# A change to a kernel

A Trainium2 kernel in Tile for eight cores. Each change is traced through the code before it is run; then its result is given, and at the end why.

## The inputs

From the reference program:

~~~python
kernel_name = 'mk_seq_postln_d1_jaxref_r8_ab09dc'
~~~

The reference program's inputs, by name, type and shape, before any split over the cores:

~~~text
L0_attn_hidden_states: bfloat16 [16, 512, 128]
L0_attn_Wq: bfloat16 [128, 128]
L0_attn_Wk: bfloat16 [128, 128]
L0_attn_Wv: bfloat16 [128, 128]
L0_attn_Wb: bfloat16 [128, 16]
L0_attn_Wo: bfloat16 [128, 128]
L0_attn_ln1: bfloat16 [128]
L0_attn_ln2: bfloat16 [128]
L0_attn_Wg: bfloat16 [128, 512]
L0_attn_Wu: bfloat16 [128, 512]
L0_attn_Wd: bfloat16 [512, 128]
L0_ffn_weight_fp8: bfloat16 [128, 128]
L0_ffn_bias: bfloat16 [128]
L0_ffn_input_scale: bfloat16 [1]
L0_ffn_weight_scale: bfloat16 [1]
~~~

## The kernel

This version passes the check below.

~~~python
import ml_dtypes
import numpy as np
from concourse import mybir
import concourse.bass as bass
OP = mybir.AluOpType
AF = mybir.ActivationFunctionType
AX = mybir.AxisListType
PE, ACT, DVE, POOL = (getattr(mybir.EngineType, n) for n in ("PE", "Activation", "DVE", "Pool"))
BF = mybir.dt.bfloat16
FH = mybir.dt.float16
F32 = mybir.dt.float32
I32 = mybir.dt.int32
NB = 2
T = 16
C = 64
CB_ = 32
POFF = [sum((15 - r) * C for r in range(s)) for s in range(16)]
QOFF = [sum(2 * (16 - 2 * r) * C for r in range(s)) for s in range(9)]
PN = 120 * C
QN = 144 * C
def input_shard_spec():
    return {"L0_attn_hidden_states": (("core_a", "core_b", "hbm"), None, None)}
def _consts():
    p = np.arange(128)
    eye = np.eye(128, dtype=np.float32)
    blk = (p[:, None] // 8 == p[None, :] // 8).astype(np.float32)
    i4 = (p[:, None] % 32 == np.arange(32)[None, :]).astype(np.float32)
    sm = ((p[:, None] // 8) % 4 == np.arange(32)[None, :] // 8).astype(np.float32)
    pm = (p[:, None] // 32 == np.arange(128)[None, :] // 32).astype(np.float32)
    cm = (p[:, None] % 8 == np.arange(8)[None, :]).astype(np.float32)
    ck = np.repeat(cm, 128, axis=1)
    qm = (p[:, None] // 32 == np.arange(4)[None, :]).astype(np.float32)
    first = np.concatenate([eye, blk, i4, sm, pm, -eye], 1)
    return first.astype(ml_dtypes.bfloat16), ck.astype(ml_dtypes.bfloat16), np.concatenate([cm, qm], 1)
def kernel(tc, ins, outs):
    nc = tc.nc
    ve, sc, pe, gp, sy = nc.vector, nc.scalar, nc.tensor, nc.gpsimd, nc.sync
    i = {k.replace("L0_", ""): v for k, v in ins.items()}
    cmat, cmask, cvec = _consts()
    cmat_d, cmask_d, cvec_d = (nc.inline_tensor(a, name=n) for a, n in ((cmat, "cmat"), (cmask, "cmask"), (cvec, "cvec")))
    with tc.sbuf_pool(name="sb", bufs=1) as sb, tc.sbuf_pool(name="wk", bufs=2) as wk, \
            tc.psum_pool(name="mm", bufs=4) as pmm, tc.psum_pool(name="big", bufs=1) as pbig:
        def tl(name, shape, dt=FH, tag=None):
            return sb.tile(shape, dt, name=name, tag=tag or name)
        def mm(dt=F32):
            return pmm.tile([128, 512], dt, name="mm", tag="mm")
        def bank(k, shape):
            return pbig.tile(shape, F32, name="big", tag=f"big{k}")
        x = tl("x", [128, 2, NB, 2, 128], BF)
        xv = i["attn_hidden_states"].rearrange("b (h p j) d -> b p h (j d)", h=2, j=2)
        xo = lambda b: x[:, :, b].rearrange("p h j d -> p h (j d)")
        sy.dma_start(out=xo(0), in_=xv[0])
        sc.dma_start(out=xo(1), in_=xv[1])
        CB = tl("CB", [128, cmat.shape[1]], BF)
        gp.dma_start(out=CB[:], in_=cmat_d[:, :])
        def load(name, shape, src, eng, dt=BF):
            t = tl(name, shape, dt)
            eng.dma_start(out=t[:], in_=src)
            return t
        wk_ = load("wk_", [128, 128], i["attn_Wk"][:, :], sy)
        ln1 = load("ln1", [128, 1], i["attn_ln1"][:].unsqueeze(1), gp)
        wq = load("wq", [128, 128], i["attn_Wq"][:, :], sy)
        wb = load("wb", [128, 16], i["attn_Wb"][:, :], gp)
        wv = load("wv", [128, 128], i["attn_Wv"][:, :], sy)
        CV = load("CV", [128, 12], cvec_d[:, :], sy, F32)
        CK = load("CK", [128, 1024], cmask_d[:, :], sy)
        ln2 = load("ln2", [128, 1], i["attn_ln2"][:].unsqueeze(1), sy)
        wo = load("wo", [128, 128], i["attn_Wo"][:, :], sy)
        wg = load("wg", [128, 512], i["attn_Wg"][:, :], sy)
        wu = load("wu", [128, 512], i["attn_Wu"][:, :], sy)
        wd = load("wd", [128, 4, 128], i["attn_Wd"].rearrange("(j p) d -> p j d", p=128), sy)
        w8 = load("w8", [128, 128], i["ffn_weight_fp8"][:, :], sy)
        bias = load("bias", [128, 128], i["ffn_bias"][:].unsqueeze(0).to_broadcast([128, 128]), sy)
        isc = load("isc", [128, 1], i["ffn_input_scale"][:].unsqueeze(0).to_broadcast([128, 1]), sy)
        wsc = load("wsc", [128, 1], i["ffn_weight_scale"][:].unsqueeze(0).to_broadcast([128, 1]), sy)
        def const(name, v, n=1):
            t = tl(name, [128, n], F32)
            ve.memset(t[:], v)
            return t
        eps6, half, warm = const("eps6", 1e-6), const("half", -0.5, 4), const("warm", 0.0)
        sc.activation(warm[:], eps6[:], AF.Sqrt)
        hot = tl("hot", [128, 512], BF)
        ve.memset(hot[:], 0.0)
        spin = mm()
        for _ in range(10):
            pe.matmul(spin[:], lhsT=hot[:, :128], rhs=hot[:], start=True, stop=True)
        l1f, l2f, isf, iinv, osc = (tl(n, [128, 1], F32) for n in ("l1f", "l2f", "isf", "iinv", "osc"))
        CH = tl("CH", [128, 576])
        ve.tensor_copy(CH[:], CB[:])
        CKH = tl("CKH", [128, 8, 128])
        idh, oneh, i4h, smh = CH[:, 0:128], CH[:, 128:256], CH[:, 256:288], CH[:, 288:320]
        padm, nidh = CH[:, 320:448].rearrange("p (g k) -> p g k", g=4), CH[:, 448:576]
        idb, oneb = CB[:, 0:128], CB[:, 128:256]
        ve.tensor_copy(l1f[:], ln1[:])
        wbx = tl("wbx", [128, 16, 8], BF)
        w8T = tl("w8T", [128, 128], BF)
        def late_params():
            gp.tensor_copy(CKH[:].rearrange("p c d -> p (c d)"), CK[:])
            ve.tensor_copy(l2f[:], ln2[:])
            ve.tensor_copy(isf[:], isc[:])
            ve.reciprocal(iinv[:], isf[:])
            ve.tensor_tensor(osc[:], isf[:], wsc[:], OP.mult)
            pw = mm(BF)
            pe.transpose(pw[:, 0:128], w8[:], idb)
            sc.copy(w8T[:], pw[:, 0:128])
        def rsqrt(out, v, eps, scale, n, name):
            u = tl(name, [128, n], F32)
            ve.tensor_scalar(u[:], v, scale, eps, OP.mult, OP.add)
            gp.tensor_tensor(out, u[:], half[:, :n], OP.pow)
        fl = lambda a: a.rearrange("p t c -> p (t c)")
        part = lambda a, b: a.rearrange("p t (h b c) -> p b t h c", h=2, b=NB)[:, b]
        own = lambda a: a.rearrange("p (t h c) -> p t h c", t=T, h=2)
        X, K = tl("X", [128, T, 3, C]), tl("K", [128, T, C])
        vs, nb_ = tl("vs", [128, T, C], tag="s0"), tl("nb", [128, T, C], tag="s1")
        nk, r2k, rq = tl("nk", [128, T, C], tag="s2"), tl("r2k", [128, T, C], F32, tag="s3"), tl("rq", [128, T, C])
        V, c_ = tl("V", [128, T, C], tag="s4"), tl("c", [128, T, C], F32)
        PK, GK = tl("PK", [128, PN], tag="PK"), tl("GK", [128, PN], tag="GK")
        PQ, GQ = tl("PQ", [128, QN], tag="PQ"), tl("GQ", [128, QN])
        for k in range(8):
            o = QOFF[k] + (16 - 2 * k) * C
            gp.memset(PQ[:, o:o + C], 0.0)
        ss, r1 = tl("ss", [128, 4, NB], F32), tl("r1", [128, 4, NB], F32)
        last = {}
        def squares(b):
            for j in range(4):
                xj = x[:, j // 2, b, j % 2, :]
                sqx = wk.tile([128, 128], BF, name="sqx")
                sc.activation(sqx[:], xj, AF.Square, accum_out=ss[:, j, b:b + 1])
            sc.activation(r1[:, :, b], ss[:, :, b], AF.Sqrt, bias=eps6[:], scale=1.0 / 128)
            ve.reciprocal(r1[:, :, b], r1[:, :, b])
        def front(b):
            xh = tl(f"xh{b}", [128, 4, 128])
            pt = mm(FH)
            xt = tl(f"xt{b}", [128, T, CB_])
            for h in range(2):
                for j in (2 * h, 2 * h + 1):
                    ve.tensor_scalar(xh[:, j, :], x[:, h, b, j % 2, :], r1[:, j, b:b + 1], None, OP.mult)
                    pe.transpose(pt[:, 128 * j:128 * j + 128], xh[:, j, :], idh)
                ve.tensor_scalar(xt[:, :, 16 * h:16 * h + 16].rearrange("p (q j) c -> p j c q", j=2),
                                 pt[:, 256 * h:256 * h + 256].rearrange("p (j c q) -> p j c q", j=2, q=8),
                                 l1f[:], None, OP.mult)
            yield
            def proj(w, o, f, sc_=1.0):
                p = mm()
                pe.matmul(p[:], lhsT=w, rhs=fl(xt[:]), start=True, stop=True)
                sc.activation(o, own(p[:]), f, scale=sc_)
            def norm(s_):
                sq = wk.tile([128, 512], BF, name="sq", tag="sq")
                ve.tensor_tensor(own(sq[:]), s_, s_, OP.mult)
                p = mm()
                pe.matmul(p[:], lhsT=oneb, rhs=sq[:], start=True, stop=True)
                rt = wk.tile([128, 512], F32, name="rt", tag=f"rt{b}")
                sc.activation(rt[:], p[:], AF.Ln, bias=eps6[:])
                return rt
            proj(wk_[:], part(K[:], b), AF.Silu)
            yield
            proj(wq[:], part(X[:, :, 2, :], b), AF.Silu)
            yield
            proj(wv[:], part(vs[:], b), AF.Silu)
            yield
            th = tl(f"th{b}", [128, 512])
            proj(wbx[:].rearrange("p h d -> p (h d)"), own(th[:]), AF.Tanh, 0.5)
            last[b] = ve.tensor_scalar(part(nb_[:], b), own(th[:]), -0.5, -0.5, OP.mult, OP.add)
            yield
            rtk = norm(part(K[:], b))
            yield
            rtq = norm(part(X[:, :, 2, :], b))
            yield
            sc.activation(part(r2k[:], b), own(rtk[:]), AF.Exp, scale=-1.0)
            yield
            sc.activation(part(nk[:], b), own(rtk[:]), AF.Exp, scale=0.5)
            yield
            sc.activation(part(rq[:], b), own(rtq[:]), AF.Exp, scale=-0.5)
            yield
        def pk_row(r, eng):
            m = 15 - r
            eng.tensor_tensor(PK[:, POFF[r]:POFF[r] + m * C].rearrange("p (t c) -> p t c", c=C), K[:, r + 1:, :],
                              K[:, r, :].unsqueeze(1).to_broadcast([128, m, C]), OP.mult)
        def gram(P, G, k):
            p = mm()
            pe.matmul(p[:], lhsT=oneh, rhs=P[:, k:k + 512], start=True, stop=True)
            sc.copy(G[:, k:k + 512], p[:])
        def pq_row(r):
            m = T - r
            o = QOFF[r // 2] + (r % 2) * (m + 2) * C
            gp.tensor_tensor(PQ[:, o:o + m * C].rearrange("p (t c) -> p t c", c=C), X[:, r:, 2, :],
                             K[:, r, :].unsqueeze(1).to_broadcast([128, m, C]), OP.mult)
        def by_tokens(o, src, j0, n):
            kj = wk.tile([128, 4, T, 8], FH, name="kj")
            ve.tensor_copy(kj[:, :n], src[:, :, 8 * j0:8 * (j0 + n)].rearrange("p t (j c) -> p j t c", c=8))
            pt = mm(FH)
            for j in range(n):
                pe.transpose(pt[:, 128 * j:128 * j + 128], kj[:, j].rearrange("p t c -> p (t c)"), idh)
            sc.copy(o[:, j0:j0 + n].rearrange("p j d -> p (j d)"), pt[:, :128 * n])
        kt, km = tl("kt", [128, 8, 128]), tl("km", [128, 8, 8, 128])
        def mask_k(c, h):
            ve.tensor_scalar(km[:, 4 * h:4 * h + 4, c, :], kt[:, 4 * h:4 * h + 4], CV[:, c:c + 1], None, OP.mult)
        def init():
            for k in range(2):
                ts = slice(8 * k, 8 * k + 8)
                a = bank(k, [128, 8, 2, C])
                acc.append(a)
                ve.tensor_tensor(V[:, ts], vs[:, ts], nk[:, ts], OP.mult)
                for q in range(2):
                    t4 = slice(8 * k + 4 * q, 8 * k + 4 * q + 4)
                    pe.matmul(a[:, 4 * q:4 * q + 4, 0, :], lhsT=nidh, rhs=V[:, t4], start=True, stop=True)
                    pe.matmul(a[:, 4 * q:4 * q + 4, 1, :], lhsT=idh, rhs=K[:, t4], start=False, stop=True, skip_group_check=True)
                ve.tensor_tensor(c_[:, ts], nb_[:, ts], r2k[:, ts], OP.mult)
        acc = []
        fill = [(c, h) for h in range(2) for c in range(8)]
        def solve():
            gk, gq = 2 * 512, 0
            for r in range(T):
                n = 15 - r
                ve.tensor_tensor(X[:, r, 0:2, :], acc[r // 8][:, r % 8],
                                 c_[:, r, :].unsqueeze(1).to_broadcast([128, 2, C]), OP.mult)
                if r == T - 1:
                    break
                g = GK[:, POFF[r]:POFF[r] + n * C].rearrange("p (t c) -> p t c", c=C)
                tm = tl(f"tm{r}_", [128, n, 2, C], tag=f"tm{r % 2}_")
                def prod(lo, hi):
                    ve.tensor_tensor(tm[:, lo:hi], g[:, lo:hi].unsqueeze(2).to_broadcast([128, hi - lo, 2, C]),
                                     X[:, r, 0:2, :].unsqueeze(1).to_broadcast([128, hi - lo, 2, C]), OP.mult)
                def add(t0, t1):
                    pe.matmul(acc[t0 // 8][:, t0 % 8:t0 % 8 + t1 - t0], lhsT=idh, rhs=tm[:, t0 - r - 1:t1 - r - 1],
                              start=False, stop=True, skip_group_check=True)
                prod(0, 1)
                add(r + 1, r + 2)
                if n > 1:
                    prod(1, n)
                    cuts = sorted({r + 2, 4, 8, 12, 16} & set(range(r + 2, 17)))
                    for t0, t1 in zip(cuts[:-1], cuts[1:]):
                        add(t0, t1)
                while gk < PN and gk < POFF[min(r + 3, 15)]:
                    gram(PK, GK, gk)
                    gk += 512
                if r >= 4:
                    for _ in range(2):
                        if gq < QN:
                            gram(PQ, GQ, gq)
                            gq += 512
                for _ in range(0 if r < 2 else 1 if r < 6 else 2):
                    if fill:
                        mask_k(*fill.pop(0))
        wt, ut, um = tl("wt", [128, 8, 128]), tl("ut", [128, 8, 128]), tl("um", [128, 8, 8, 128])
        S4 = tl("S4", [128, C, 32])
        ap, sf = tl("ap", [128, C, 4, 32], tag="PK"), tl("sf", [128, C, 4, 32], tag="GK")
        sp = []
        def mask_u(j, eng):
            eng.tensor_tensor(um[:, j], ut[:, j, :].unsqueeze(1).to_broadcast([128, 8, 128]), CKH[:], OP.mult)
        def block(j, split=False):
            p = mm()
            for g in range(4):
                o, gs = p[32 * g:32 * g + 32, :256], slice(32 * g, 32 * g + 32)
                pe.matmul(o, lhsT=wt[:, j, gs], rhs=km[:, j, :, gs], start=True, stop=True,
                          tile_position=(0, 32 * g), skip_group_check=True)
                pe.matmul(o, lhsT=CH[:, gs], rhs=i4h.unsqueeze(1).to_broadcast([128, 8, 32]), start=False, stop=True,
                          tile_position=(0, 32 * g), skip_group_check=True)
            for g in range(4):
                gs = slice(32 * g, 32 * g + 32)
                pe.matmul(sp[j // 4][gs, 8 * (j % 4):8 * (j % 4) + 8, :], lhsT=kt[:, j, gs], rhs=um[:, j, :, gs],
                          start=(j % 2 == 0), stop=True, tile_position=(0, 32 * g), skip_group_check=True)
            for g in range(4):
                o, i_ = ap[:, 8 * j:8 * j + 8, g, :], p[:, :256].rearrange("p (c k) -> p c k", k=32)
                if split and g > 1:
                    ve.tensor_scalar(o, i_, CV[:, 8 + g:9 + g], None, OP.mult)
                else:
                    sc.activation(o, i_, AF.Copy, scale=CV[:, 8 + g:9 + g])
        at = lambda b, c: 32 * (c // 16) + 16 * b + c % 16
        def pad(b, c, eng):
            k = at(b, c)
            eng.tensor_tensor(sf[:, k:k + 4], S4[:, k:k + 4, :].unsqueeze(2).to_broadcast([128, 4, 4, 32]),
                              padm.unsqueeze(1).to_broadcast([128, 4, 4, 32]), OP.mult)
        def chain(b):
            for c in range(CB_ - 1):
                k, k1 = at(b, c), at(b, c + 1)
                with tc.high_priority():
                    if c:
                        pe.matmul(sp[c // 16][:, k % 32, :], lhsT=ap[:, k].rearrange("p g k -> p (g k)"), rhs=S4[:, k, :],
                                  start=False, stop=True, skip_group_check=True)
                    ve.tensor_tensor(S4[:, k1, :], sp[c // 16][:, k % 32, :], smh, OP.mult)
                if c % 4 == 3:
                    pad(b, c - 3, ve)
                yield
        ov = outs[0].rearrange("(r b) (h p j) d -> h b p r (j d)", b=NB, h=2, j=2)
        def tail(hh):
            cs = slice(32 * hh, 32 * hh + 32)
            if hh:
                for b in range(NB):
                    pad(b, 28, ve)
            ou = bank(hh, [128, NB, 2, T, 16])
            for b in range(NB):
                k = 32 * hh + 16 * b
                pe.matmul(ou[:, b, 0], lhsT=idh, rhs=X[:, :, 0, k:k + 16], start=True, stop=True)
            for c in range(16):
                for b in range(NB):
                    k = 32 * hh + 16 * b + c
                    pe.matmul(ou[:, b, :, :, c].rearrange("p k t -> p t k"), lhsT=sf[:, k].rearrange("p g k -> p (g k)"),
                              rhs=X[:, :, 1:3, k], start=False, stop=True, skip_group_check=True)
                if c % 4 == 3:
                    yield
            U = wk.tile([128, T, 32], FH, name="U")
            sc.copy(U[:].rearrange("p t (b c) -> p b t c", b=NB), ou[:, :, 0])
            yield
            for k in range(8):
                m = T - 2 * k
                pr = wk.tile([128, 2, m, 32], FH, name="pr")
                g = GQ[:, QOFF[k]:QOFF[k + 1]].rearrange("p (e t c) -> p e t c", e=2, c=C)
                ve.tensor_tensor(pr[:], g[:, :, :, cs], U[:, 2 * k:2 * k + 2, :].unsqueeze(2).to_broadcast([128, 2, m, 32]), OP.mult)
                for b in range(NB):
                    for e in range(2):
                        pe.matmul(ou[:, b, 1, 2 * k + e:], lhsT=idh, rhs=pr[:, e, e:, 16 * b:16 * b + 16],
                                  start=False, stop=True, skip_group_check=True)
                if k % 2:
                    yield
            oT = tl("oT", [128, NB, 2, 16, 8])
            for b in range(NB):
                tj = lambda a: a.rearrange("p (q j) c -> p j c q", j=2)
                ve.tensor_tensor(oT[:, b], tj(ou[:, b, 1]), tj(rq[:, :, 32 * hh + 16 * b:32 * hh + 16 * b + 16]), OP.mult)
            yield
            xs = x[:, hh].rearrange("p b j d -> p (b j) d")
            v4 = lambda a: a.rearrange("p (j d) -> p j d", j=4)
            f4 = lambda a: a.rearrange("p j d -> p (j d)")
            ph = mm()
            for j in range(4):
                pe.matmul(ph[:, 128 * j:128 * j + 128], lhsT=oT[:, j // 2, j % 2].rearrange("p c q -> p (c q)"),
                          rhs=wo[:], start=(j == 0), stop=True, skip_group_check=True)
            h = tl("h", [128, 4, 128], F32, "s0")
            ve.tensor_tensor(h[:], v4(ph[:]), xs, OP.add)
            ss, r2 = tl(f"ssh{hh}", [128, 4], F32), tl(f"r2{hh}", [128, 4], F32)
            for j in range(4):
                sqx = wk.tile([128, 128], BF, name="sqx")
                sc.activation(sqx[:], h[:, j, :], AF.Square, accum_out=ss[:, j:j + 1])
            yield
            rsqrt(r2[:], ss[:], 1e-6, 1.0 / 128, 4, f"r2u{hh}")
            hx = tl("hx", [128, 4, 128], F32, "s2")
            gp.tensor_tensor(hx[:], h[:], xs, OP.add)
            yield
            y = tl("y", [128, 4, 128])
            pt = mm(FH)
            for j in range(4):
                sc.activation(y[:, j, :], h[:, j, :], AF.Copy, scale=r2[:, j:j + 1])
                pe.transpose(pt[:, 128 * j:128 * j + 128], y[:, j, :], idh)
            yT = tl("yT", [128, 512])
            sc.activation(yT[:], pt[:], AF.Copy, scale=l2f[:])
            yield
            a = tl("a", [128, 4, 512], BF, "s3")
            for f in range(4):
                pg, pu = mm(), mm()
                pe.matmul(pg[:], lhsT=wg[:, 128 * f:128 * f + 128], rhs=yT[:], start=True, stop=True)
                pe.matmul(pu[:], lhsT=wu[:, 128 * f:128 * f + 128], rhs=yT[:], start=True, stop=True)
                sg = wk.tile([128, 512], F32, name="sg")
                sc.activation(sg[:], pg[:], AF.Silu)
                ve.tensor_tensor(a[:, f, :], pu[:], sg[:], OP.mult)
                yield
            pd = mm()
            for j in range(4):
                for f in range(4):
                    pe.matmul(pd[:, 128 * j:128 * j + 128], lhsT=a[:, f, 128 * j:128 * j + 128], rhs=wd[:, f, :],
                              start=(j == 0 and f == 0), stop=True, skip_group_check=True)
            z = tl("z", [128, 4, 128], F32, "s4")
            ve.tensor_tensor(z[:], v4(pd[:]), hx[:], OP.add)
            yield
            def moments(z, name, inv=None):
                st, mv, rs, nm = (tl(f"{name}{q}{hh}", [128, 4] + n, F32) for q, n in (("st", [6]), ("mv", [2]), ("rs", []), ("nm", [])))
                for j in range(4):
                    ve.bn_stats(st[:, j, :], z[:, j, :])
                for j in range(4):
                    ve.bn_aggr(mv[:, j, :], st[:, j, :])
                rsqrt(rs[:], mv[:, :, 1], 1e-5, 1.0, 4, f"{name}u{hh}")
                if inv is not None:
                    ve.tensor_scalar(rs[:], rs[:], inv, None, OP.mult)
                ve.scalar_tensor_tensor(nm[:], mv[:, :, 0], -1.0, rs[:], OP.mult, OP.mult)
                return rs, nm
            rs, nm = moments(z, "l1", iinv[:])
            yield
            x1 = tl("x1", [128, 4, 128], F32, "s1")
            for j in range(4):
                sc.activation(x1[:, j, :], z[:, j, :], AF.Identity, scale=rs[:, j:j + 1], bias=nm[:, j:j + 1])
            xc, ex, xq = tl("xc", [128, 512], F32), tl("ex", [128, 512], F32), tl("xq", [128, 512])
            ve.tensor_scalar(xc[:], f4(x1[:]), 448.0, -448.0, OP.min, OP.max)
            ve.tensor_scalar(ex[:].bitcast(I32), xc[:].bitcast(I32), 0x7F800000, None, OP.bitwise_and)
            ve.tensor_scalar(ex[:], ex[:], 2.0 ** -6, 1.5 * 2.0 ** 20, OP.max, OP.mult)
            ve.tensor_tensor(xc[:], xc[:], ex[:], OP.add)
            ve.tensor_tensor(xq[:], xc[:], ex[:], OP.subtract)
            xb1 = tl("xb1", [128, 4, 128], F32)
            gp.tensor_scalar(xb1[:], x1[:], isf[:], 0.0, OP.mult, OP.add)
            gp.tensor_tensor(xb1[:], xb1[:], bias[:].unsqueeze(1).to_broadcast([128, 4, 128]), OP.add)
            yield
            pt = mm(FH)
            for j in range(4):
                pe.transpose(pt[:, 128 * j:128 * j + 128], xq[:, 128 * j:128 * j + 128], idh)
            xqT = tl("xqT", [128, 512])
            sc.copy(xqT[:], pt[:])
            po = mm()
            for j in range(4):
                pe.matmul(po[:, 128 * j:128 * j + 128], lhsT=xqT[:, 128 * j:128 * j + 128], rhs=w8T[:],
                          start=(j == 0), stop=True, skip_group_check=True)
            z2 = tl("z2", [128, 4, 128], F32)
            ve.scalar_tensor_tensor(z2[:], v4(po[:]), osc[:], xb1[:], OP.mult, OP.add)
            yield
            rs, nm = moments(z2, "l2")
            yield
            mine = tl(f"mine{hh}", [128, 512], BF)
            for j in range(4):
                sc.activation(mine[:, 128 * j:128 * j + 128], z2[:, j, :], AF.Identity, scale=rs[:, j:j + 1], bias=nm[:, j:j + 1])
            yield
            ev = tl(f"ev{hh}", [128, 8, 512], BF, tag=("PQ", "km")[hh])
            with tc.collective(replica_groups=[list(range(8))], shared_outs=[ev[:]], sems=1) as cc:
                (recv,) = cc.sems
                cc.remote_dma_broadcast_einops(ev[:], mine[:], remote_sem=recv, repeat="R p f -> S p R f")
                cc.wait_inc(recv, 16, acquire=[ev[:]])
            for b in range(NB):
                (sy if b else sc).dma_start(out=ov[hh, b], in_=ev[:, :, 256 * b:256 * b + 256])
        def run(gens):
            gens = list(gens)
            while gens:
                for g in list(gens):
                    if next(g, gens) is gens:
                        gens.remove(g)
        for b in range(NB):
            squares(b)
        gp.tensor_copy(wbx[:], wb[:].unsqueeze(2).to_broadcast([128, 16, 8]))
        run(front(b) for b in range(NB))
        for r in range(10, 15):
            pk_row(r, gp)
        for r in range(T):
            pq_row(r)
        for r in (0, 1):
            pk_row(r, ve)
        for k in range(2):
            gram(PK, GK, 512 * k)
        by_tokens(kt, K, 0, 4)
        by_tokens(kt, K, 4, 4)
        for r in range(2, 10):
            pk_row(r, ve)
        init()
        for _ in range(4):
            mask_k(*fill.pop(0))
        with tc.issue_after(last[1].ins):
            late_params()
        solve()
        chains = [chain(b) for b in range(NB)]
        with tc.manual_schedule(engines={PE}):
            ve.memset(S4[:, 0, :], 0.0)
            ve.memset(S4[:, 16, :], 0.0)
            by_tokens(ut, X[:, :, 0, :], 0, 4)
            by_tokens(wt, X[:, :, 1, :], 0, 4)
            mask_u(0, ve)
            mask_u(2, ve)
            by_tokens(ut, X[:, :, 0, :], 4, 4)
            by_tokens(wt, X[:, :, 1, :], 4, 4)
            for j in range(4, 8):
                mask_u(j, gp)
            sp += [bank(k, [128, 32, 32]) for k in range(2)]
            block(0, True)
            block(2, True)
            mask_u(1, ve)
            mask_u(3, ve)
            for c in range(17):
                for g in chains:
                    next(g)
                if c in (1, 3, 7, 9, 13, 14):
                    block({1: 1, 3: 3, 7: 4, 9: 6, 13: 5, 14: 7}[c])
        back = [tail(0)]
        for c in range(17, CB_ - 1):
            for g in chains:
                next(g)
            for g in list(back):
                if next(g, back) is back:
                    back.remove(g)
        run(back + [tail(1)])
~~~

## The check

Each version is built for the chip and then run in the instruction-level simulator with its race detector on. The run must end, and the outputs must be finite and agree with the reference within bounds. A version can fail by a data race, a semaphore race, a deadlock, NaN or inf, wrong values, a read of memory that it has not written, or a refusal by the build. The simulator fills memory that was never written with NaN and refuses most reads of bytes that still belong to an earlier tile. Tile gives a tile its slot at its first write; tiles of one tag take their slots in the order in which the code first writes them, while other ready work may be reordered; a deadlock over slots is found when the kernel is built.

## Change 1, to the kernel above

~~~diff
--- before.py
+++ after.py
@@ -193,27 +193,33 @@
                 pe.transpose(pt[:, 128 * j:128 * j + 128], kj[:, j].rearrange("p t c -> p (t c)"), idh)
             sc.copy(o[:, j0:j0 + n].rearrange("p j d -> p (j d)"), pt[:, :128 * n])
         kt, km = tl("kt", [128, 8, 128]), tl("km", [128, 8, 8, 128])
+        fill = [(c, 0) for c in range(8)]
+        def mask_kp(j):
+            gp.tensor_tensor(km[:, j], kt[:, j, :].unsqueeze(1).to_broadcast([128, 8, 128]), CKH[:], OP.mult)
         def mask_k(c, h):
             ve.tensor_scalar(km[:, 4 * h:4 * h + 4, c, :], kt[:, 4 * h:4 * h + 4], CV[:, c:c + 1], None, OP.mult)
+        acc = []
         def init():
             for k in range(2):
                 ts = slice(8 * k, 8 * k + 8)
-                a = bank(k, [128, 8, 2, C])
+                ve.tensor_tensor(V[:, ts], vs[:, ts], nk[:, ts], OP.mult)
+                ve.tensor_tensor(c_[:, ts], nb_[:, ts], r2k[:, ts], OP.mult)
+            for q in range(4):
+                a = bank(q, [128, 4, 2, C])
                 acc.append(a)
-                ve.tensor_tensor(V[:, ts], vs[:, ts], nk[:, ts], OP.mult)
-                for q in range(2):
-                    t4 = slice(8 * k + 4 * q, 8 * k + 4 * q + 4)
-                    pe.matmul(a[:, 4 * q:4 * q + 4, 0, :], lhsT=nidh, rhs=V[:, t4], start=True, stop=True)
-                    pe.matmul(a[:, 4 * q:4 * q + 4, 1, :], lhsT=idh, rhs=K[:, t4], start=False, stop=True, skip_group_check=True)
-                ve.tensor_tensor(c_[:, ts], nb_[:, ts], r2k[:, ts], OP.mult)
-        acc = []
-        fill = [(c, h) for h in range(2) for c in range(8)]
+                tq = lambda t: t.rearrange("p (i q) c -> p q i c", q=4)[:, q]
+                pe.matmul(a[:, :, 0, :], lhsT=nidh, rhs=tq(V[:]), start=True, stop=True)
+                pe.matmul(a[:, :, 1, :], lhsT=idh, rhs=tq(K[:]), start=False, stop=True, skip_group_check=True)
         def solve():
             gk, gq = 2 * 512, 0
+            later = []
             for r in range(T):
                 n = 15 - r
-                ve.tensor_tensor(X[:, r, 0:2, :], acc[r // 8][:, r % 8],
+                ve.tensor_tensor(X[:, r, 0:2, :], acc[r % 4][:, r // 4],
                                  c_[:, r, :].unsqueeze(1).to_broadcast([128, 2, C]), OP.mult)
+                for f in later:
+                    f()
+                later = []
                 if r == T - 1:
                     break
                 g = GK[:, POFF[r]:POFF[r] + n * C].rearrange("p (t c) -> p t c", c=C)
@@ -221,27 +227,28 @@
                 def prod(lo, hi):
                     ve.tensor_tensor(tm[:, lo:hi], g[:, lo:hi].unsqueeze(2).to_broadcast([128, hi - lo, 2, C]),
                                      X[:, r, 0:2, :].unsqueeze(1).to_broadcast([128, hi - lo, 2, C]), OP.mult)
-                def add(t0, t1):
-                    pe.matmul(acc[t0 // 8][:, t0 % 8:t0 % 8 + t1 - t0], lhsT=idh, rhs=tm[:, t0 - r - 1:t1 - r - 1],
+                def add(t0, k, tm=tm, r=r):
+                    pe.matmul(acc[t0 % 4][:, t0 // 4:t0 // 4 + k], lhsT=idh,
+                              rhs=tm[:, t0 - r - 1:t0 - r + 4 * (k - 1)] if k == 1 else tm[:, bass.DynSlice(t0 - r - 1, k, step=4)],
                               start=False, stop=True, skip_group_check=True)
                 prod(0, 1)
-                add(r + 1, r + 2)
+                add(r + 1, 1)
                 if n > 1:
                     prod(1, n)
-                    cuts = sorted({r + 2, 4, 8, 12, 16} & set(range(r + 2, 17)))
-                    for t0, t1 in zip(cuts[:-1], cuts[1:]):
-                        add(t0, t1)
-                while gk < PN and gk < POFF[min(r + 3, 15)]:
-                    gram(PK, GK, gk)
-                    gk += 512
-                if r >= 4:
-                    for _ in range(2):
-                        if gq < QN:
-                            gram(PQ, GQ, gq)
-                            gq += 512
-                for _ in range(0 if r < 2 else 1 if r < 6 else 2):
-                    if fill:
-                        mask_k(*fill.pop(0))
+                    for t0 in (r + 2, r + 3, r + 4):
+                        if t0 < T:
+                            add(t0, (T - 1 - t0) // 4 + 1)
+                    if r + 5 < T:
+                        later.append(lambda t0=r + 5, add=add: add(t0, (T - 1 - t0) // 4 + 1))
+                for _ in range(2):
+                    if gk < PN:
+                        gram(PK, GK, gk)
+                        gk += 512
+                    elif gq < QN:
+                        gram(PQ, GQ, gq)
+                        gq += 512
+                if r >= 3 and fill:
+                    mask_k(*fill.pop(0))
         wt, ut, um = tl("wt", [128, 8, 128]), tl("ut", [128, 8, 128]), tl("um", [128, 8, 8, 128])
         S4 = tl("S4", [128, C, 32])
         ap, sf = tl("ap", [128, C, 4, 32], tag="PK"), tl("sf", [128, C, 4, 32], tag="GK")
@@ -258,7 +265,7 @@
                           tile_position=(0, 32 * g), skip_group_check=True)
             for g in range(4):
                 gs = slice(32 * g, 32 * g + 32)
-                pe.matmul(sp[j // 4][gs, 8 * (j % 4):8 * (j % 4) + 8, :], lhsT=kt[:, j, gs], rhs=um[:, j, :, gs],
+                pe.matmul(sp[j // 2][gs, 8 * (j % 2):8 * (j % 2) + 8, :], lhsT=kt[:, j, gs], rhs=um[:, j, :, gs],
                           start=(j % 2 == 0), stop=True, tile_position=(0, 32 * g), skip_group_check=True)
             for g in range(4):
                 o, i_ = ap[:, 8 * j:8 * j + 8, g, :], p[:, :256].rearrange("p (c k) -> p c k", k=32)
@@ -273,142 +280,148 @@
                               padm.unsqueeze(1).to_broadcast([128, 4, 4, 32]), OP.mult)
         def chain(b):
             for c in range(CB_ - 1):
-                k, k1 = at(b, c), at(b, c + 1)
+                k, k1, q = at(b, c), at(b, c + 1), sp[2 * (c // 16) + b]
                 with tc.high_priority():
                     if c:
-                        pe.matmul(sp[c // 16][:, k % 32, :], lhsT=ap[:, k].rearrange("p g k -> p (g k)"), rhs=S4[:, k, :],
+                        pe.matmul(q[:, c % 16, :], lhsT=ap[:, k].rearrange("p g k -> p (g k)"), rhs=S4[:, k, :],
                                   start=False, stop=True, skip_group_check=True)
-                    ve.tensor_tensor(S4[:, k1, :], sp[c // 16][:, k % 32, :], smh, OP.mult)
+                    ve.tensor_tensor(S4[:, k1, :], q[:, c % 16, :], smh, OP.mult)
                 if c % 4 == 3:
                     pad(b, c - 3, ve)
                 yield
         ov = outs[0].rearrange("(r b) (h p j) d -> h b p r (j d)", b=NB, h=2, j=2)
-        def tail(hh):
-            cs = slice(32 * hh, 32 * hh + 32)
+        mine = [tl(f"mine{hh}", [128, NB, 256], BF) for hh in range(2)]
+        F32S = ("h", "hx", "z", "x1", "xc", "ex", "xb1", "z2")
+        FHS = ("oT", "y", "yT", "xq", "xqT", "a")
+        OLD = dict(h="s0", hx="s2", z="s4", x1="s1", a="s3")
+        bufs = {}
+        def tail_bufs(hh):
             if hh:
-                for b in range(NB):
-                    pad(b, 28, ve)
-            ou = bank(hh, [128, NB, 2, T, 16])
-            for b in range(NB):
-                k = 32 * hh + 16 * b
-                pe.matmul(ou[:, b, 0], lhsT=idh, rhs=X[:, :, 0, k:k + 16], start=True, stop=True)
+                w, v = tl("w32", [128, 4096], F32, "um"), tl("w16", [128, 8192], FH, "km")
+            for n, k in enumerate(F32S):
+                bufs[k, hh] = w[:, 512 * n:512 * n + 512] if hh else tl(k, [128, 512], F32, OLD.get(k))[:]
+            for n, k in enumerate(FHS):
+                m = 2048 if k == "a" else 512
+                bufs[k, hh] = v[:, 512 * n:512 * n + m] if hh else tl(k, [128, m], FH, OLD.get(k))[:]
+        def tail(b, hh):
+            k0 = 32 * hh + 16 * b
+            cs = slice(k0, k0 + 16)
+            buf = lambda k: bufs[k, hh].rearrange("p (b f) -> p b f", b=NB)[:, b]
+            j2 = lambda a: a.rearrange("p (j d) -> p j d", j=2)
+            if hh:
+                pad(b, 28, ve)
+            ou = bank(2 * hh + b, [128, 2, T, 16])
+            pe.matmul(ou[:, 0], lhsT=idh, rhs=X[:, :, 0, cs], start=True, stop=True)
             for c in range(16):
-                for b in range(NB):
-                    k = 32 * hh + 16 * b + c
-                    pe.matmul(ou[:, b, :, :, c].rearrange("p k t -> p t k"), lhsT=sf[:, k].rearrange("p g k -> p (g k)"),
-                              rhs=X[:, :, 1:3, k], start=False, stop=True, skip_group_check=True)
-                if c % 4 == 3:
+                k = k0 + c
+                pe.matmul(ou[:, :, :, c].rearrange("p k t -> p t k"), lhsT=sf[:, k].rearrange("p g k -> p (g k)"),
+                          rhs=X[:, :, 1:3, k], start=False, stop=True, skip_group_check=True)
+                if c % 8 == 7:
                     yield
-            U = wk.tile([128, T, 32], FH, name="U")
-            sc.copy(U[:].rearrange("p t (b c) -> p b t c", b=NB), ou[:, :, 0])
+            U = wk.tile([128, T, 16], FH, name="U", tag=f"U{b}")
+            sc.copy(U[:], ou[:, 0])
             yield
             for k in range(8):
                 m = T - 2 * k
-                pr = wk.tile([128, 2, m, 32], FH, name="pr")
+                pr = wk.tile([128, 2, m, 16], FH, name="pr", tag=f"pr{b}")
                 g = GQ[:, QOFF[k]:QOFF[k + 1]].rearrange("p (e t c) -> p e t c", e=2, c=C)
-                ve.tensor_tensor(pr[:], g[:, :, :, cs], U[:, 2 * k:2 * k + 2, :].unsqueeze(2).to_broadcast([128, 2, m, 32]), OP.mult)
-                for b in range(NB):
-                    for e in range(2):
-                        pe.matmul(ou[:, b, 1, 2 * k + e:], lhsT=idh, rhs=pr[:, e, e:, 16 * b:16 * b + 16],
-                                  start=False, stop=True, skip_group_check=True)
+                ve.tensor_tensor(pr[:], g[:, :, :, cs], U[:, 2 * k:2 * k + 2, :].unsqueeze(2).to_broadcast([128, 2, m, 16]), OP.mult)
+                for e in range(2):
+                    pe.matmul(ou[:, 1, 2 * k + e:], lhsT=idh, rhs=pr[:, e, e:], start=False, stop=True, skip_group_check=True)
                 if k % 2:
                     yield
-            oT = tl("oT", [128, NB, 2, 16, 8])
-            for b in range(NB):
-                tj = lambda a: a.rearrange("p (q j) c -> p j c q", j=2)
-                ve.tensor_tensor(oT[:, b], tj(ou[:, b, 1]), tj(rq[:, :, 32 * hh + 16 * b:32 * hh + 16 * b + 16]), OP.mult)
-            yield
-            xs = x[:, hh].rearrange("p b j d -> p (b j) d")
-            v4 = lambda a: a.rearrange("p (j d) -> p j d", j=4)
-            f4 = lambda a: a.rearrange("p j d -> p (j d)")
+            oT = j2(buf("oT"))
+            tj = lambda a: a.rearrange("p (q j) c -> p j c q", j=2)
+            ve.tensor_tensor(oT.rearrange("p j (c q) -> p j c q", q=8), tj(ou[:, 1]), tj(rq[:, :, cs]), OP.mult)
+            yield
+            xs = x[:, hh, b]
             ph = mm()
-            for j in range(4):
-                pe.matmul(ph[:, 128 * j:128 * j + 128], lhsT=oT[:, j // 2, j % 2].rearrange("p c q -> p (c q)"),
-                          rhs=wo[:], start=(j == 0), stop=True, skip_group_check=True)
-            h = tl("h", [128, 4, 128], F32, "s0")
-            ve.tensor_tensor(h[:], v4(ph[:]), xs, OP.add)
-            ss, r2 = tl(f"ssh{hh}", [128, 4], F32), tl(f"r2{hh}", [128, 4], F32)
-            for j in range(4):
+            for j in range(2):
+                pe.matmul(ph[:, 128 * j:128 * j + 128], lhsT=oT[:, j], rhs=wo[:], start=(j == 0), stop=True, skip_group_check=True)
+            h = j2(buf("h"))
+            ve.tensor_tensor(h, j2(ph[:, :256]), xs, OP.add)
+            ss, r2 = tl(f"ssh{b}{hh}", [128, 2], F32), tl(f"r2{b}{hh}", [128, 2], F32)
+            for j in range(2):
                 sqx = wk.tile([128, 128], BF, name="sqx")
                 sc.activation(sqx[:], h[:, j, :], AF.Square, accum_out=ss[:, j:j + 1])
             yield
-            rsqrt(r2[:], ss[:], 1e-6, 1.0 / 128, 4, f"r2u{hh}")
-            hx = tl("hx", [128, 4, 128], F32, "s2")
-            gp.tensor_tensor(hx[:], h[:], xs, OP.add)
-            yield
-            y = tl("y", [128, 4, 128])
+            rsqrt(r2[:], ss[:], 1e-6, 1.0 / 128, 2, f"r2u{b}{hh}")
+            hx = j2(buf("hx"))
+            gp.tensor_tensor(hx, h, xs, OP.add)
+            yield
+            y = j2(buf("y"))
             pt = mm(FH)
-            for j in range(4):
+            for j in range(2):
                 sc.activation(y[:, j, :], h[:, j, :], AF.Copy, scale=r2[:, j:j + 1])
                 pe.transpose(pt[:, 128 * j:128 * j + 128], y[:, j, :], idh)
-            yT = tl("yT", [128, 512])
-            sc.activation(yT[:], pt[:], AF.Copy, scale=l2f[:])
-            yield
-            a = tl("a", [128, 4, 512], BF, "s3")
+            yT = buf("yT")
+            sc.activation(yT, pt[:, :256], AF.Copy, scale=l2f[:])
+            yield
+            a = buf("a").rearrange("p (f t) -> p f t", f=4)
             for f in range(4):
-                pg, pu = mm(), mm()
-                pe.matmul(pg[:], lhsT=wg[:, 128 * f:128 * f + 128], rhs=yT[:], start=True, stop=True)
-                pe.matmul(pu[:], lhsT=wu[:, 128 * f:128 * f + 128], rhs=yT[:], start=True, stop=True)
-                sg = wk.tile([128, 512], F32, name="sg")
-                sc.activation(sg[:], pg[:], AF.Silu)
-                ve.tensor_tensor(a[:, f, :], pu[:], sg[:], OP.mult)
+                pg = mm()
+                pe.matmul(pg[:, :256], lhsT=wg[:, 128 * f:128 * f + 128], rhs=yT, start=True, stop=True)
+                pe.matmul(pg[:, 256:], lhsT=wu[:, 128 * f:128 * f + 128], rhs=yT, start=False, stop=True, skip_group_check=True)
+                sg = wk.tile([128, 256], F32, name="sg", tag=f"sg{b}")
+                sc.activation(sg[:], pg[:, :256], AF.Silu)
+                ve.tensor_tensor(a[:, f, :], pg[:, 256:], sg[:], OP.mult)
                 yield
             pd = mm()
-            for j in range(4):
+            for j in range(2):
                 for f in range(4):
                     pe.matmul(pd[:, 128 * j:128 * j + 128], lhsT=a[:, f, 128 * j:128 * j + 128], rhs=wd[:, f, :],
                               start=(j == 0 and f == 0), stop=True, skip_group_check=True)
-            z = tl("z", [128, 4, 128], F32, "s4")
-            ve.tensor_tensor(z[:], v4(pd[:]), hx[:], OP.add)
+            z = j2(buf("z"))
+            ve.tensor_tensor(z, j2(pd[:, :256]), hx, OP.add)
             yield
             def moments(z, name, inv=None):
-                st, mv, rs, nm = (tl(f"{name}{q}{hh}", [128, 4] + n, F32) for q, n in (("st", [6]), ("mv", [2]), ("rs", []), ("nm", [])))
-                for j in range(4):
+                st, mv, rs, nm = (tl(f"{name}{q}{b}{hh}", [128, 2] + n, F32) for q, n in (("st", [6]), ("mv", [2]), ("rs", []), ("nm", [])))
+                for j in range(2):
                     ve.bn_stats(st[:, j, :], z[:, j, :])
-                for j in range(4):
+                for j in range(2):
                     ve.bn_aggr(mv[:, j, :], st[:, j, :])
-                rsqrt(rs[:], mv[:, :, 1], 1e-5, 1.0, 4, f"{name}u{hh}")
+                rsqrt(rs[:], mv[:, :, 1], 1e-5, 1.0, 2, f"{name}u{b}{hh}")
                 if inv is not None:
                     ve.tensor_scalar(rs[:], rs[:], inv, None, OP.mult)
                 ve.scalar_tensor_tensor(nm[:], mv[:, :, 0], -1.0, rs[:], OP.mult, OP.mult)
                 return rs, nm
             rs, nm = moments(z, "l1", iinv[:])
             yield
-            x1 = tl("x1", [128, 4, 128], F32, "s1")
-            for j in range(4):
+            x1 = j2(buf("x1"))
+            for j in range(2):
                 sc.activation(x1[:, j, :], z[:, j, :], AF.Identity, scale=rs[:, j:j + 1], bias=nm[:, j:j + 1])
-            xc, ex, xq = tl("xc", [128, 512], F32), tl("ex", [128, 512], F32), tl("xq", [128, 512])
-            ve.tensor_scalar(xc[:], f4(x1[:]), 448.0, -448.0, OP.min, OP.max)
-            ve.tensor_scalar(ex[:].bitcast(I32), xc[:].bitcast(I32), 0x7F800000, None, OP.bitwise_and)
-            ve.tensor_scalar(ex[:], ex[:], 2.0 ** -6, 1.5 * 2.0 ** 20, OP.max, OP.mult)
-            ve.tensor_tensor(xc[:], xc[:], ex[:], OP.add)
-            ve.tensor_tensor(xq[:], xc[:], ex[:], OP.subtract)
-            xb1 = tl("xb1", [128, 4, 128], F32)
-            gp.tensor_scalar(xb1[:], x1[:], isf[:], 0.0, OP.mult, OP.add)
-            gp.tensor_tensor(xb1[:], xb1[:], bias[:].unsqueeze(1).to_broadcast([128, 4, 128]), OP.add)
+            xc, ex, xq = buf("xc"), buf("ex"), buf("xq")
+            ve.tensor_scalar(xc, buf("x1"), 448.0, -448.0, OP.min, OP.max)
+            ve.tensor_scalar(ex.bitcast(I32), xc.bitcast(I32), 0x7F800000, None, OP.bitwise_and)
+            ve.tensor_scalar(ex, ex, 2.0 ** -6, 1.5 * 2.0 ** 20, OP.max, OP.mult)
+            ve.tensor_tensor(xc, xc, ex, OP.add)
+            ve.tensor_tensor(xq, xc, ex, OP.subtract)
+            xb1 = j2(buf("xb1"))
+            gp.tensor_scalar(xb1, x1, isf[:], 0.0, OP.mult, OP.add)
+            gp.tensor_tensor(xb1, xb1, bias[:].unsqueeze(1).to_broadcast([128, 2, 128]), OP.add)
             yield
             pt = mm(FH)
-            for j in range(4):
+            for j in range(2):
                 pe.transpose(pt[:, 128 * j:128 * j + 128], xq[:, 128 * j:128 * j + 128], idh)
-            xqT = tl("xqT", [128, 512])
-            sc.copy(xqT[:], pt[:])
+            xqT = buf("xqT")
+            sc.copy(xqT, pt[:, :256])
             po = mm()
-            for j in range(4):
+            for j in range(2):
                 pe.matmul(po[:, 128 * j:128 * j + 128], lhsT=xqT[:, 128 * j:128 * j + 128], rhs=w8T[:],
                           start=(j == 0), stop=True, skip_group_check=True)
-            z2 = tl("z2", [128, 4, 128], F32)
-            ve.scalar_tensor_tensor(z2[:], v4(po[:]), osc[:], xb1[:], OP.mult, OP.add)
+            z2 = j2(buf("z2"))
+            ve.scalar_tensor_tensor(z2, j2(po[:, :256]), osc[:], xb1, OP.mult, OP.add)
             yield
             rs, nm = moments(z2, "l2")
             yield
-            mine = tl(f"mine{hh}", [128, 512], BF)
-            for j in range(4):
-                sc.activation(mine[:, 128 * j:128 * j + 128], z2[:, j, :], AF.Identity, scale=rs[:, j:j + 1], bias=nm[:, j:j + 1])
-            yield
-            ev = tl(f"ev{hh}", [128, 8, 512], BF, tag=("PQ", "km")[hh])
+            for j in range(2):
+                sc.activation(mine[hh][:, b, 128 * j:128 * j + 128], z2[:, j, :], AF.Identity, scale=rs[:, j:j + 1], bias=nm[:, j:j + 1])
+            yield
+        def gather(hh):
+            ev = tl(f"ev{hh}", [128, 8, 512], BF, tag=("PQ", "GQ")[hh])
             with tc.collective(replica_groups=[list(range(8))], shared_outs=[ev[:]], sems=1) as cc:
                 (recv,) = cc.sems
-                cc.remote_dma_broadcast_einops(ev[:], mine[:], remote_sem=recv, repeat="R p f -> S p R f")
+                cc.remote_dma_broadcast_einops(ev[:], mine[hh][:].rearrange("p b f -> p (b f)"), remote_sem=recv, repeat="R p f -> S p R f")
                 cc.wait_inc(recv, 16, acquire=[ev[:]])
             for b in range(NB):
                 (sy if b else sc).dma_start(out=ov[hh, b], in_=ev[:, :, 256 * b:256 * b + 256])
@@ -435,10 +448,12 @@
         for r in range(2, 10):
             pk_row(r, ve)
         init()
-        for _ in range(4):
+        for _ in range(3):
             mask_k(*fill.pop(0))
         with tc.issue_after(last[1].ins):
             late_params()
+        for j in range(4, 8):
+            mask_kp(j)
         solve()
         chains = [chain(b) for b in range(NB)]
         with tc.manual_schedule(engines={PE}):
@@ -452,7 +467,7 @@
             by_tokens(wt, X[:, :, 1, :], 4, 4)
             for j in range(4, 8):
                 mask_u(j, gp)
-            sp += [bank(k, [128, 32, 32]) for k in range(2)]
+            sp += [bank(k, [128, 16, 32]) for k in range(4)]
             block(0, True)
             block(2, True)
             mask_u(1, ve)
@@ -462,11 +477,22 @@
                     next(g)
                 if c in (1, 3, 7, 9, 13, 14):
                     block({1: 1, 3: 3, 7: 4, 9: 6, 13: 5, 14: 7}[c])
-        back = [tail(0)]
+        tail_bufs(0)
+        back = [tail(b, 0) for b in range(NB)]
         for c in range(17, CB_ - 1):
             for g in chains:
                 next(g)
+            for g in back:
+                next(g)
+        tail_bufs(1)
+        front2 = [tail(b, 1) for b in range(NB)]
+        while front2 or back:
+            for g in list(front2):
+                if next(g, back) is back:
+                    front2.remove(g)
             for g in list(back):
-                if next(g, back) is back:
+                if next(g, front2) is front2:
                     back.remove(g)
-        run(back + [tail(1)])
+                    if not back:
+                        gather(0)
+        gather(1)
~~~

### Trace

1. The diff, hunk by hunk.
 - `fill` shrinks to 8 entries (h=0). `mask_kp(j)` fills `km[:, j]` on GpSimd from `kt` and `CKH`.
 - `init`: `acc` becomes four tiles `[128, 4, 2, C]` on tags big0..big3, with token t in bank t % 4, row t // 4.
 - `solve`: strided `add` by `bass.DynSlice`, a deferred add in `later`, and a new gram schedule of two calls per step.
 - `block`/`chain`: `sp` becomes four tiles, indexed `j // 2` and `2 * (c // 16) + b`.
 - Tails are per (b, hh). `tail_bufs` takes s0..s4 and named tags for hh=0, and tags um and km for hh=1. `mine` is hoisted, and `gather` puts `ev1` on tag GQ.
 - Driver: three early masks, `mask_kp` for 4..7, four `sp` banks, and a new interleave of the tails.

2. PSUM space. `[128, 4, 2, 64]` fp32 is 512 × 4 = 2048 bytes, one bank. Four of these plus the four `mm` slots make 8 banks. `sp` at 16 × 32 × 4 = 2048 bytes and `ou` at 2 × 16 × 16 × 4 = 2048 bytes fit too.

3. Init accumulation. `a[:, :, 0, :]` has start=True and clears its bank's bits. `a[:, :, 1, :]` has start=False and lands on clear bits, so it overwrites. This is the first idiom for a shared bank in the Trainium skill's PSUM page. `tq` picks tokens 4i+q, matching `acc[r % 4][:, r // 4]`. Closed.

4. Do the adds cover every token?
 - r=0: `add(1, 1)`. Then t0=2 gives k=(15-2)//4+1=4 (tokens 2, 6, 10, 14), t0=3 gives 3, 7, 11, 15, and t0=4 gives 4, 8, 12. Deferred t0=5 gives 5, 9, 13. All of 1..15 are covered once.
 - tm indices for t0=2 are 1, 5, 9, 13 out of 15.
 - r=7, n=8: 8; then 9, 13; 10, 14; 11, 15; deferred 12. Complete.
 - r=13: 14, then 15. r=14: 15 only, with `n > 1` false.
 
 With k=1 the slice is `t0-r-1 : t0-r`, one row. How `DynSlice` checks its end cannot be formed from the printed lines; the indices it names are in range.

5. Is the deferred add late for its reader or its slot? It runs at r+1 after the X write, and token r+5 is read at step r+5. Its tm has tag `tm{r % 2}_`, next taken at r+2. The lambda binds `add=add`, whose defaults bind `tm` and `r`. Closed.

6. Are the PK grams ahead of their readers? Before step r, `gk` = 1024 + 1024r, and step r needs POFF[r+1].
 - r=0 needs 960, has 1024. r=1 needs 1856, has 2048. r=2 needs 2688, has 3072. r=4 needs 4160, has 5120. r=6 needs 5376, has 7168. From r=7 all 7680 are there.
 
 PK closes.

7. Are all PQ grams issued? PN = 120 × 64 = 7680 = 15 × 512. Two are made before `solve`, leaving 13. QN = 144 × 64 = 9216 = 18 × 512, so 18 are needed. The total demand is 31. The loop `for _ in range(2): if gk < PN: ... elif gq < QN:` lies after `if r == T - 1: break`, so it runs for r = 0..14, which is 15 × 2 = 30 calls.
 - r=0..5: 12 PK grams, gk = 1024 + 6144 = 7168.
 - r=6: first trip is PK at 7168 (gk becomes 7680), second is PQ at 0 (gq = 512).
 - r=7..14: 16 PQ grams, gq = 512 + 8192 = 8704.
 - r=15 breaks first.
 
 The gram at 8704 is never issued. The old code ran two PQ grams for r=4..14, 22 chances for 18, so the shortfall is new.

8. Is GQ[:, 8704:9216] written elsewhere? The only writers of GQ are `gram(PQ, GQ, gq)` in `solve`. The driver calls only `gram(PK, GK, 512 * k)`. GQ has its own tag, and the only other tile there is `ev1`, created in `gather(1)` at the end. Those bytes are therefore never written before the tails.

9. Is that range read? `tail` takes `g = GQ[:, QOFF[k]:QOFF[k + 1]]` for k in 0..7.
 - QOFF[6] = 2 × (16+14+12+10+8+6) × 64 = 8448 and QOFF[7] = 8960, with m = 4. The e=1 half starts at 8448 + 4 × 64 = 8704, entirely unwritten.
 - k=7 covers 8960..9216, all unwritten.
 
 `ve.tensor_tensor(pr[:], g[:, :, :, cs], ...)` reads both halves. The product goes by `pe.matmul(ou[:, 1, 2 * k + e:], ... rhs=pr[:, e, e:])` into tokens 13 to 15, then into `oT` and the output. The first such read is in `tail(0, 0)` at k=6. Nothing masks it.

10. Masks. `fill` has 8 entries; 3 early and one per step from r=3 empties it by r=7. `km[:, 4:8]` comes from `mask_kp`, with `CKH` written in `late_params` first. GpSimd touches only SBUF here. Closed.

11. `sp` banks. Chunk j covers k = 8j..8j+7, in bank j // 2 = k // 16, and `2 * (c // 16) + b` equals `at(b, c) // 16`. Start is true for even j; issue order 0, 2, 1, 3, 4, 6, 5, 7 puts each even j before its odd partner. Chains with c ≥ 16 touch banks 2 and 3 after blocks 4..7. Closed.

12. Tail buffers. w32 is 4096 × 4 = 16384 bytes, equal to um; w16 is 8192 × 2 = 16384, equal to km. In w16, `a` takes 2560..4608. um and km are last read in block 7, at c=14, before `tail_bufs(1)`. s3 held 4096 bytes, and `a` for hh=0 takes 4096. `ev1` needs 8192 bytes of GQ's 18432 and is created after the last GQ read.

13. The shared `pg` bank: the gate matmul has start=True, the up matmul start=False on disjoint columns; ScalarE and VectorE readers of one bank within a tile are serialised. Each tail makes more than 14 yields (2+1+4+1+1+1+1+4 is already 15), so the bare `next(g)` over 14 trips cannot run out.

14. Weighing. The banks, strided adds and buffer reuse hold as traced. The one certain fault, on every schedule, is the missing 31st gram, leaving 512 columns of GQ unwritten and read by the tails at k=6 and 7. The first event is the read of unwritten SBUF. The forecast is a failure by that read, with NaN reporting the nearest alternative.

Verdict before the run: it reads memory that it has not written, or goes out of bounds (chance of passing: 3 in 100).

### Result

The version read memory that it had not written, or went out of bounds.

~~~text
concourse.bass_interp.WorkerFailure: Worker process crashed during simulation: 1 (exit code 1), 2 (exit code 1), 3 (exit code 1), 4 (exit code 1), 5 (exit code 1), 6 (exit code 1), 7 (exit code 1), 8 (exit code 1)
Worker 1 raised RuntimeError: Attempt to read data for sbuf tensor GQ_186 (id: 49) accessed memory that's partially uninitialized
(The other workers' errors are in this exception's `raised`, and on stderr.)
~~~

## Trying a fix

Steps 7 to 9 found this. The message's GQ_186 is tile GQ, partially uninitialized in columns 8704 to 9215. A repair owes the 31st gram; placed at r == T - 2, it fills the tile before any tail. The other counted queue, fill, empties by r=7.

~~~diff
--- before.py
+++ after.py
@@ -241,5 +241,5 @@
                     if r + 5 < T:
                         later.append(lambda t0=r + 5, add=add: add(t0, (T - 1 - t0) // 4 + 1))
-                for _ in range(2):
+                for _ in range(3 if r == T - 2 else 2):
                     if gk < PN:
                         gram(PK, GK, gk)
~~~

At r=14 the three trips start at gq = 7680, 8192 and 8704, so gq ends at 9216 and all of GQ is written. Their source is whole: pq_row and the memset pads cover PQ up to 9216. The extra call only takes one more turn of the mm tag and needs no new space. What remains is a fault in the tails or in gather that the early crash hid; steps 11 to 13 and a recount of the buffer offsets speak against one. Chance of passing: 88 in 100.

The patched version passed the check.

The run confirms that one more `gram(PQ, GQ, gq)` is enough and that no second fault lay behind the crash under this check; the patched version was not run on a chip. The patch cures the fault, because the last 512 columns are now computed from PQ. It gives up no part of the change and only adds one gram to the step at r=14. Any step from r=7 to r=13 could take the third trip instead.

## Why change 1 failed

The deciding rule is that every byte a `tensor_tensor` reads from a tile needs a writer before it; it comes from the check. Before the change, the separate PQ loop had four more chances than it needed, which kept these columns filled. A chip would be harmed too (not run): by the code, leftover SBUF bytes would enter tokens 13 to 15 of each 16-token chunk of the output in place of the gram's sums.

The trace in hindsight. The forecast was right. Step 7 decided it by counting the calls against the demand, and steps 8 and 9 followed the missing columns to their reader. Step 4 left the end check of `DynSlice` open. The patched version keeps those slices and passes, which settles that for the build and the simulator, as it does for the new bank layout and the reused um, km and GQ slots. Step 13's claim that the readers of `pg` are serialised rests on the builder's tracking.

To carry over. When a change merges two work queues into one fixed number of calls per loop step, count the trips that really run before the break and compare them with the summed demand, then see who reads the last item.
